# A change to a kernel

A Trainium2 kernel in Tile for eight cores. Each change is traced through the code before it is run; then its result is given, and at the end why.

## The inputs

From the reference program:

~~~python
kernel_name = 'mk_sandwich_d1_jaxref_r8_b0f2b5'
~~~

The reference program's inputs, by name, type and shape, before any split over the cores:

~~~text
L0_attn_x: bfloat16 [8, 256, 256]
L0_attn_Wq: bfloat16 [256, 256]
L0_attn_Wk: bfloat16 [256, 64]
L0_attn_Wv: bfloat16 [256, 64]
L0_attn_Wo: bfloat16 [256, 256]
L0_attn_b_out: bfloat16 [256]
L0_ffn_w_router: bfloat16 [8, 256]
L0_ffn_wg: bfloat16 [8, 640, 256]
L0_ffn_wu: bfloat16 [8, 640, 256]
L0_ffn_wd: bfloat16 [8, 256, 640]
L0_ffn_sg: bfloat16 [2, 640, 256]
L0_ffn_su: bfloat16 [2, 640, 256]
L0_ffn_sd: bfloat16 [2, 256, 640]
~~~

## The kernel

This version passes the check below.

~~~python
import numpy as np
import concourse.bass as bass
from concourse import mybir
F32 = mybir.dt.float32
BF = mybir.dt.bfloat16
H16 = mybir.dt.float16
ACT = mybir.ActivationFunctionType
ALU = mybir.AluOpType
AX = mybir.AxisListType
T, D, NH, NG, HD = 256, 256, 32, 8, 8
E, I = 8, 640
PMAX = 60000.0
HOLD = 15
FALLBACK = True
SCALE = 1.0 / np.sqrt(8.0)
NEG = -1.0e30
def input_shard_spec():
    return {"L0_attn_x": (("core_a", "core_b", "hbm"), None, None)}
def _consts():
    h = np.zeros((128, 1664), np.float32)
    h[:, 0:128] = np.eye(128)
    inv = 1.0 / 10000.0 ** (np.arange(0, HD, 2, dtype=np.float32) / HD)
    fr = np.outer(np.arange(T, dtype=np.float32), inv)
    p = np.arange(128)
    h[:, 128:128 + T] = np.cos(fr).T[p % 4]
    h[:, 128 + T:128 + 2 * T] = np.sin(fr).T[p % 4] * np.where(p % 8 < 4, -1.0, 1.0)[:, None]
    for k in range(4):
        h[:, 640 + 128 * k:768 + 128 * k] = ((p % 32) // 8 == k)[:, None]
        h[:, 1152 + 128 * k:1280 + 128 * k] = (p // 32 == k)[:, None]
    sel = np.zeros((128, 4, 128), np.float32)
    for j in range(4):
        for g in range(4):
            for d in range(8):
                sel[32 * g + 8 * j + d, j, 32 * g + d] = 1.0
    f = np.zeros((128, 142), np.float32)
    f[:, 0:128] = np.eye(128)
    for k in range(4):
        f[:, 128 + k] = (p % 32) // 8 == k
    f[:, 132] = p % 32 != 8
    f[:, 133] = -1.0 * (p % 32 == 8)
    for k in range(4):
        f[:, 134 + k] = p // 32 == k
    for tb in range(2):
        f[:, 138 + tb] = 1.0 / ((p + 128 * tb) * 2.0 ** -7 + 2.0 ** -14)
    b = np.zeros((128, 256), np.float32)
    b[:, 0:128] = np.where(p[None, :] > p[:, None], NEG, 0.0)
    b[:, 128:] = np.eye(128)
    return h, sel.reshape(128, 512), f, b
def kernel(tc, ins, outs):
    nc = tc.nc
    x_d = ins["L0_attn_x"]
    h_np, sel_np, f_np, b_np = _consts()
    import ml_dtypes
    ch_d = nc.inline_tensor(h_np.astype(np.float16), name="ch16")
    cs_d = nc.inline_tensor(sel_np.astype(np.float16), name="csel")
    cf_d = nc.inline_tensor(f_np, name="cf32")
    cb_d = nc.inline_tensor(b_np.astype(ml_dtypes.bfloat16), name="cbf")
    SYNC = mybir.DependencyInfo(mybir.DependencyClass.Sync, mybir.DependencyReason.DATA)
    with tc.sbuf_pool(name="w", bufs=1) as wp, tc.sbuf_pool(name="wk", bufs=3) as wk, \
            tc.psum_pool(name="ps", bufs=3) as ps:
        BUFS = {"s2": 3, "ms": 1, "pv": 1}
        def P(shape, dt, tag):
            return ps.tile(shape, dt, tag=tag, name=tag, bufs=BUFS[tag])
        def S2():
            return P([128, 2, 512], F32, "s2")
        MANUAL = {mybir.EngineType.PE, mybir.EngineType.Activation, mybir.EngineType.DVE, mybir.EngineType.Pool}
        msched = tc.manual_schedule(engines=MANUAL)
        msched.__enter__()
        res = wp.tile([128, 2, D + 2], BF, name="res")
        wz = wp.tile([128, 512], H16, name="wz")
        nc.vector.memset(wz[:], 0.0)
        wbank = P([128, 512], F32, "pv")
        def warm(n):
            for _ in range(n):
                nc.tensor.matmul(wbank[:], lhsT=wz[:, 0:128], rhs=wz[:], start=True, stop=True, skip_group_check=True)
        x_sb = wp.tile([128, 2, D], BF, name="x_sb")
        wq = wp.tile([128, 2, 256], BF, name="wq")
        wkk = wp.tile([128, 2, 64], BF, name="wkk")
        wv = wp.tile([128, 2, 64], BF, name="wv")
        ch = wp.tile([128, 640], H16, name="ch")
        cm = wp.tile([128, 2, 4, 128], H16, name="cm")
        cf = wp.tile([128, f_np.shape[1]], F32, name="cf")
        cb = wp.tile([128, 256], BF, name="cb")
        cs = wp.tile([128, 4, 128], H16, name="cs")
        wo = wp.tile([128, 2, 256], BF, name="wo")
        bo = wp.tile([1, 256], BF, name="bo")
        wr = wp.tile([8, 256], BF, name="wr")
        nc.sync.dma_start(out=x_sb[:, 0, :], in_=x_d[0, 0:128])
        nc.scalar.dma_start(out=wkk[:], in_=ins["L0_attn_Wk"].rearrange("(k p) c -> p k c", p=128))
        nc.sync.dma_start(out=wq[:], in_=ins["L0_attn_Wq"].rearrange("(k p) c -> p k c", p=128))
        nc.scalar.dma_start(out=ch[:], in_=ch_d[:, 0:640])
        nc.sync.dma_start(out=x_sb[:, 1, :], in_=x_d[0, 128:256])
        nc.scalar.dma_start(out=cm[:].rearrange("p a j t -> p (a j t)"), in_=ch_d[:, 640:1664])
        nc.sync.dma_start(out=wv[:], in_=ins["L0_attn_Wv"].rearrange("(k p) c -> p k c", p=128))
        def late_loads():
            nc.gpsimd.dma_start(out=wo[:], in_=ins["L0_attn_Wo"].rearrange("(k p) c -> p k c", p=128))
            nc.gpsimd.dma_start(out=bo[:], in_=ins["L0_attn_b_out"].rearrange("(o c) -> o c", o=1))
            nc.gpsimd.dma_start(out=cf[:], in_=cf_d[:, :])
            nc.gpsimd.dma_start(out=cb[:], in_=cb_d[:, :])
            nc.gpsimd.dma_start(out=wr[:], in_=ins["L0_ffn_w_router"][:, :])
            nc.gpsimd.dma_start(out=cs[:].rearrange("p j m -> p (j m)"), in_=cs_d[:, :])
        identh = ch[:, 0:128]
        cosT = ch[:, 128:128 + T]
        sinT = ch[:, 128 + T:128 + 2 * T]
        ident32 = cf[:, 0:128]
        lo = cf[:, 138:140]
        maskb = cb[:, 0:128]
        identb = cb[:, 128:256]
        nc.scalar.preload_act_table(ACT.Exp)
        nhalf = wp.tile([128, 2], F32, name="nhalf")
        nc.gpsimd.memset(nhalf[:], -0.5)
        econ = wp.tile([128, 8], F32, name="econ")
        nc.gpsimd.memset(econ[:], float(np.exp(1.0)))
        va = wp.tile([128, 2, NG, 9], H16, name="va")
        nc.gpsimd.memset(va[:, :, :, 8:9], 1.0)
        ones = wp.tile([1, 128], BF, name="ones")
        nc.gpsimd.memset(ones[:], 1.0)
        onec = wp.tile([128, 1], BF, name="onec")
        nc.gpsimd.memset(res[:, 1, D:D + 2], 0.0)
        nc.gpsimd.memset(onec[:], 1.0)
        rank = wp.tile([128, 8], F32, name="rank")
        for e in range(8):
            nc.gpsimd.memset(rank[:, e:e + 1], float(8 - e))
        warm(8)
        tri = wp.tile([128, 512], H16, name="tri")
        nc.gpsimd.memset(tri[:], 1.0)
        nc.gpsimd.affine_select(out=tri[:], in_=tri[:], pattern=[[0, 4], [1, 128]], compare_op=ALU.is_ge,
                                fill=0.0, base=0, channel_multiplier=-1)
        def ln_stats(src, name, keep=None):
            pool = wk if keep is None else wp
            mv = pool.tile([128, 2], F32, name=f"{name}mv{keep}")
            ve = pool.tile([128, 1], F32, name=f"{name}ve{keep}")
            rs = wk.tile([128, 1], F32, name=name + "rs")
            st = wk.tile([128, 6], F32, name=name + "st")
            first = nc.vector.bn_stats(out=st[:], in_=src)
            nc.vector.bn_aggr(out=mv[:], in_=st[:])
            nc.vector.tensor_scalar_add(out=ve[:], in0=mv[:, 1:2], scalar1=1e-5)
            nc.gpsimd.tensor_tensor(out=rs[:], in0=ve[:], in1=nhalf[:, 0:1], op=ALU.pow)
            if keep is not None:
                xmv[keep], xve[keep] = mv, ve
            return mv, rs, first
        xmv, xve = {}, {}
        wqk = wp.tile([128, 2, 2, 2, 256], BF, name="wqk")
        xnT = wp.tile([128, 2, T], H16, name="xnT")
        v1 = wq[:].rearrange("p k (h d) -> p k h d", d=8)
        kv = wkk[:].rearrange("p k (g d) -> p k g d", d=8)
        v2 = wqk[:, :, 1, 0, :].rearrange("p k (h d) -> p k h d", d=8)
        def ln1_apply(b, mv, rs):
            xn = wk.tile([128, D], H16, name="xn")
            nc.vector.tensor_scalar(out=xn[:], in0=x_sb[:, b, :], scalar1=mv[:, 0:1], scalar2=rs[:],
                                    op0=ALU.subtract, op1=ALU.mult)
            return xn
        def ln1_transpose(b, xn):
            tp = P([128, 2, 128], H16, "ms")
            for k in range(2):
                nc.tensor.transpose(tp[:, k, :], xn[:, 128 * k:128 * k + 128], identh)
            nc.scalar.copy(out=xnT[:, :, 128 * b:128 * b + 128], in_=tp[:])
        mv0, rs0, gate = ln_stats(x_sb[:, 0, :], "l1", 0)
        for k in range(2):
            wka = wqk[:, k, 0, 1, :].rearrange("p (g j d) -> p g j d", g=8, j=4)
            wkr = wqk[:, k, 1, 1, :].rearrange("p (g j d) -> p g j d", g=8, j=4)
            nc.vector.tensor_copy(out=wka, in_=kv[:, k].unsqueeze(2).broadcast_to([128, 8, 4, 8]))
            nc.gpsimd.tensor_copy(out=wkr[:, :, :, 0:4], in_=kv[:, k, :, 4:8].unsqueeze(2).broadcast_to([128, 8, 4, 4]))
            nc.gpsimd.tensor_copy(out=wkr[:, :, :, 4:8], in_=kv[:, k, :, 0:4].unsqueeze(2).broadcast_to([128, 8, 4, 4]))
        nc.scalar.copy(out=v2[:, :, :, 0:4], in_=v1[:, :, :, 4:8])
        nc.scalar.copy(out=v2[:, :, :, 4:8], in_=v1[:, :, :, 0:4])
        xn0 = ln1_apply(0, mv0, rs0)
        ln1_transpose(0, xn0)
        warm(1)
        mv1, rs1, _ = ln_stats(x_sb[:, 1, :], "l1", 1)
        xn1 = ln1_apply(1, mv1, rs1)
        late_loads()
        def tload(shape, name, src):
            t_ = wp.tile(shape, BF, name=name)
            i_ = nc.sync.dma_start_transpose(out=t_[:], in_=src)
            tc.add_manual_dep(i_.ins, gate.ins.name, SYNC, reason="weights after the first loads")
            return t_
        ffw = []
        for nm, e2 in [("s", 0)] + [("w", e) for e in range(4)]:
            g = tload([128, 2, 2 * I], f"{nm}g{e2}", ins[f"L0_ffn_{nm}g"][2 * e2:2 * e2 + 2].rearrange("e i h -> (e i) h"))
            u = tload([128, 2, 2 * I], f"{nm}u{e2}", ins[f"L0_ffn_{nm}u"][2 * e2:2 * e2 + 2].rearrange("e i h -> (e i) h"))
            d = tload([128, 5, 2 * D], f"{nm}d{e2}", ins[f"L0_ffn_{nm}d"][2 * e2:2 * e2 + 2].rearrange("e h i -> (e h) i"))
            ffw += [(g, u, d, 0), (g, u, d, 1)]
        qk = wp.tile([128, 2, 2, T], H16, name="qk")
        qbd = wp.tile([128, 2, 4, T], H16, name="qbd")
        kg = wp.tile([128, 2, 4, T], H16, name="kg")
        def project_pe(b):
            tsl = slice(128 * b, 128 * b + 128)
            pr = [P([128, 4, 128], F32, "pv"), S2()[:, 0, :].rearrange("p (a t) -> p a t", a=4)]
            for ar in (1, 0):
                for q in range(2):
                    for c in range(2):
                        for k in range(2):
                            w_ = wq[:, k, 128 * c:128 * c + 128] if (ar, q) == (0, 0) else wqk[:, k, ar, q, 128 * c:128 * c + 128]
                            nc.tensor.matmul(pr[ar][:, 2 * q + c, :], lhsT=w_, rhs=xnT[:, k, tsl], start=(k == 0), stop=(k == 1))
            return pr
        def rotary(b, pr):
            tsl = slice(128 * b, 128 * b + 128)
            r16 = wk.tile([128, 4, 128], H16, name="r16")
            nc.scalar.copy(out=r16[:], in_=pr[1])
            t1 = wk.tile([128, 4, 128], H16, name="t1")
            nc.vector.tensor_tensor(out=t1[:], in0=pr[0][:],
                                    in1=cosT[:, tsl].unsqueeze(1).broadcast_to([128, 4, 128]), op=ALU.mult)
            t2 = wk.tile([128, 4, 128], H16, name="t2")
            nc.vector.tensor_tensor(out=t2[:], in0=r16[:], in1=sinT[:, tsl].unsqueeze(1).broadcast_to([128, 4, 128]), op=ALU.mult)
            nc.vector.tensor_tensor(out=qk[:, :, :, tsl].rearrange("p q c t -> p (q c) t"), in0=t1[:], in1=t2[:], op=ALU.add)
            for hf in range(2):
                nc.vector.tensor_tensor(out=kg[:, hf, :, tsl], in0=qk[:, 1, hf, tsl].unsqueeze(1).broadcast_to([128, 4, 128]),
                                        in1=cm[:, 1], op=ALU.mult)
                nc.vector.tensor_tensor(out=qbd[:, hf, :, tsl], in0=qk[:, 0, hf, tsl].unsqueeze(1).broadcast_to([128, 4, 128]),
                                        in1=cm[:, 0], op=ALU.mult)
        def project_v():
            v = P([128, 2, 64], F32, "ms")
            for b in range(2):
                for k in range(2):
                    nc.tensor.matmul(v[:, b, :], lhsT=xnT[:, k, 128 * b:128 * b + 128], rhs=wv[:, k, :], start=(k == 0), stop=(k == 1))
            nc.scalar.copy(out=va[:, :, :, 0:8], in_=v[:].rearrange("p b (g d) -> p b g d", d=8))
        pr0 = project_pe(0)
        rotary(0, pr0)
        ln1_transpose(1, xn1)
        pr1 = project_pe(1)
        rotary(1, pr1)
        ctxT = wp.tile([128, 2, T], H16, name="ctxT")
        x1 = wp.tile([128, 2, D], F32, name="x1")
        xfT = wp.tile([128, 2, T], F32, name="xfT")
        xbT = wp.tile([128, 2, T], BF, name="xbT")
        every = wp.tile([128, 2, 8, D + 2], BF, name="every")
        okt = wp.tile([128, 2, NH], BF, name="okt")
        comb = wp.tile([128, 2, 8], F32, name="comb")
        sca = wp.tile([128, 2, 8], F32, name="sca")
        wrT = wp.tile([128, 2, 8], F32, name="wrT")
        acc = wp.tile([128, 2, D], F32, name="acc")
        jobs = [[(0, u // 4, u % 4, 0), (0, (u + 1) // 4, (u + 1) % 4, 0)] for u in range(0, 8, 2)]
        jobs += [[(1, u // 4, u % 4, 0), (1, u // 4, u % 4, 1)] for u in range(8)]
        pts, pvt = {}, {}
        def S(i):
            st = S2()
            for z, (tb, hf, gg, sb) in enumerate(jobs[i]):
                nc.tensor.matmul(st[:, z, :], lhsT=kg[:, hf, gg, 128 * sb:128 * sb + 128],
                                 rhs=qbd[:, hf, :, 128 * tb:128 * tb + 128], start=True, stop=True, skip_group_check=True)
            pt = wk.tile([128, 2, 512], H16, name="pt", bufs=6)
            nc.scalar.activation(out=pt[:], in_=st[:], func=ACT.Exp, scale=float(SCALE))
            z0 = 0 if tb == 0 else 1
            sel = pt[:, z0:2, :].rearrange("p z (j t) -> p (z j) t", j=4)
            if i in (1, 2, 3):
                sel = pt[:, 1, :].rearrange("p (j t) -> p j t", j=4)
                nc.vector.tensor_tensor(out=pt[:, 0, :], in0=pt[:, 0, :], in1=tri[:], op=ALU.mult)
                z0 = 1
            nc.gpsimd.affine_select(out=sel, in_=sel, pattern=[[0, 4 * (2 - z0)], [1, 128]], compare_op=ALU.is_ge,
                                    fill=0.0, base=0, channel_multiplier=-1)
            pts[i] = pt
        def fill(n):
            idle = S2()
            for _ in range(n):
                nc.tensor.matmul(idle[:, 0, :], lhsT=wz[:, 0:128], rhs=wz[:], start=True, stop=True, skip_group_check=True)
        def V(i):
            pt = pts[i]
            for z, (tb, hf, gg, sb) in enumerate(jobs[i]):
                if sb != tb:
                    continue
                if tb not in pvt:
                    pvt[tb] = P([128, NH, 9], F32, "pv")
                for j in range(4):
                    for s2 in range(tb + 1):
                        nc.tensor.matmul(pvt[tb][:, 16 * hf + 4 * gg + j, :], lhsT=pt[:, s2 if tb else z, 128 * j:128 * j + 128],
                                         rhs=va[:, s2, 4 * hf + gg, :], start=(s2 == 0), stop=(s2 == tb))
        def check(tb, rc):
            hi = wk.tile([128, NH], F32, name="hi")
            nc.vector.tensor_scalar(out=hi[:], in0=rc[:], scalar1=1.0 / PMAX, scalar2=None, op0=ALU.is_ge)
            nc.vector.scalar_tensor_tensor(out=okt[:, tb, :], in0=rc[:], scalar=lo[:, tb:tb + 1], in1=hi[:],
                                           op0=ALU.is_le, op1=ALU.mult)
        def post(tb, pv):
            tsl = slice(128 * tb, 128 * tb + 128)
            rc = wk.tile([128, NH], F32, name="rc")
            nc.vector.reciprocal(out=rc[:], in_=pv[:, :, 8])
            ctx = wk.tile([128, NH, 8], H16, name="ctx")
            nc.vector.tensor_tensor(out=ctx[:], in0=pv[:, :, 0:8], in1=rc[:].unsqueeze(2).broadcast_to([128, NH, 8]), op=ALU.mult)
            yield
            cp = P([128, 2, 128], H16, "ms")
            for k in range(2):
                nc.tensor.transpose(cp[:, k, :], ctx[:].rearrange("p h d -> p (h d)")[:, 128 * k:128 * k + 128], identh)
            nc.vector.tensor_copy(out=ctxT[:, :, tsl], in_=cp[:])
            yield
            ao = P([128, D], F32, "ms")
            nc.tensor.matmul(ao[:], lhsT=ones[:], rhs=bo[:], start=True, stop=False)
            for k in range(2):
                nc.tensor.matmul(ao[:], lhsT=ctxT[:, k, tsl], rhs=wo[:, k, :], start=False, stop=(k == 1))
            mv, rs, _ = ln_stats(ao[:], "l2")
            xa = wk.tile([128, D], F32, name="xa")
            sxa = wk.tile([128, 1], F32, name="sxa")
            nc.vector.scalar_tensor_tensor(out=xa[:], in0=ao[:], scalar=2.0 / D, in1=x_sb[:, tb, :], op0=ALU.mult, op1=ALU.mult,
                                           accum_out=sxa[:])
            mm = wk.tile([128, 1], F32, name="mm")
            nc.vector.scalar_tensor_tensor(out=mm[:], in0=mv[:, 0:1], scalar=-2.0, in1=xmv[tb][:, 0:1], op0=ALU.mult, op1=ALU.mult)
            cov2 = wk.tile([128, 1], F32, name="cov2")
            nc.vector.tensor_tensor(out=cov2[:], in0=sxa[:], in1=mm[:], op=ALU.add)
            yield
            t3 = wk.tile([128, 1], F32, name="t3")
            nc.vector.scalar_tensor_tensor(out=t3[:], in0=mv[:, 1:2], scalar=rs[:], in1=cov2[:], op0=ALU.mult, op1=ALU.add)
            v3 = wk.tile([128, 1], F32, name="v3")
            nc.vector.scalar_tensor_tensor(out=v3[:], in0=t3[:], scalar=rs[:], in1=xve[tb][:], op0=ALU.mult, op1=ALU.add)
            rs3 = wk.tile([128, 1], F32, name="rs3")
            nc.gpsimd.tensor_tensor(out=rs3[:], in0=v3[:], in1=nhalf[:, 0:1], op=ALU.pow)
            an = wk.tile([128, D], F32, name="an")
            nc.vector.tensor_scalar(out=an[:], in0=ao[:], scalar1=mv[:, 0:1], scalar2=rs[:], op0=ALU.subtract, op1=ALU.mult)
            nc.vector.tensor_tensor(out=x1[:, tb, :], in0=an[:], in1=x_sb[:, tb, :], op=ALU.add)
            yield
            xnf = wk.tile([128, D], F32, name="xnf")
            nc.vector.tensor_scalar(out=xnf[:], in0=x1[:, tb, :], scalar1=xmv[tb][:, 0:1], scalar2=rs3[:],
                                    op0=ALU.subtract, op1=ALU.mult)
            yield
            xl = S2()[:, 0, :]
            xp = xl[:, 0:256].rearrange("p (k t) -> p k t", k=2)
            for k in range(2):
                nc.tensor.transpose(xp[:, k, :], xnf[:, 128 * k:128 * k + 128], ident32)
            nc.vector.tensor_copy(out=xbT[:, :, tsl], in_=xp)
            nc.vector.tensor_copy(out=xfT[:, :, tsl], in_=xp)
            yield
            lg = xl[:, 256:264]
            for k in range(2):
                nc.tensor.matmul(lg, lhsT=xfT[:, k, tsl], rhs=wrT[:, k, :], start=(k == 0), stop=(k == 1))
            nl = wk.tile([128, 8], F32, name="nl")
            nc.vector.tensor_scalar_mul(out=nl[:], in0=lg, scalar1=-1.0)
            nc.gpsimd.tensor_tensor(out=sca[:, tb, :], in0=econ[:], in1=nl[:], op=ALU.pow)
            yield
            check(tb, rc)
        def router():
            sc = wk.tile([128, 2, 8], F32, name="sc")
            nc.vector.tensor_scalar_add(out=sc[:], in0=sca[:], scalar1=1.0)
            nc.vector.reciprocal(out=sc[:], in_=sc[:])
            cur = sc
            sels = []
            for r in range(2):
                mx = wk.tile([128, 2], F32, name="mx")
                nc.vector.reduce_max(out=mx[:], in_=cur[:], axis=AX.X)
                eq = wk.tile([128, 2, 8], F32, name="eq")
                nc.vector.tensor_tensor(out=eq[:], in0=cur[:], in1=mx[:].unsqueeze(2).broadcast_to([128, 2, 8]), op=ALU.is_equal)
                yield
                nc.vector.tensor_tensor(out=eq[:], in0=eq[:], in1=rank[:].unsqueeze(1).broadcast_to([128, 2, 8]), op=ALU.mult)
                k1 = wk.tile([128, 2], F32, name="k1")
                nc.vector.reduce_max(out=k1[:], in_=eq[:], axis=AX.X)
                oh = wk.tile([128, 2, 8], F32, name="oh")
                nc.vector.tensor_tensor(out=oh[:], in0=eq[:], in1=k1[:].unsqueeze(2).broadcast_to([128, 2, 8]), op=ALU.is_equal)
                sels.append((mx, oh))
                yield
                if r == 0:
                    cur = wk.tile([128, 2, 8], F32, name="cur2")
                    nc.vector.scalar_tensor_tensor(out=cur[:], in0=oh[:], scalar=-4.0, in1=sc[:], op0=ALU.mult, op1=ALU.add)
            tot = wk.tile([128, 2], F32, name="tot")
            nc.vector.tensor_tensor(out=tot[:], in0=sels[0][0][:], in1=sels[1][0][:], op=ALU.add)
            nc.vector.reciprocal(out=tot[:], in_=tot[:])
            sel = wk.tile([128, 2, 8], F32, name="sel")
            nc.vector.tensor_tensor(out=sel[:], in0=sels[0][1][:], in1=sels[1][1][:], op=ALU.add)
            yield
            nc.vector.tensor_tensor(out=sel[:], in0=sel[:], in1=sc[:], op=ALU.mult)
            nc.vector.tensor_tensor(out=comb[:], in0=sel[:], in1=tot[:].unsqueeze(2).broadcast_to([128, 2, 8]), op=ALU.mult)
        def step(g, n=1):
            for _ in range(n):
                next(g, None)
        ORDER = [(0, 0), (1, 0), (2, 0), (0, 1), (1, 1), (2, 1), (3, 0), (4, 0), (3, 1), (4, 1)]
        def ffn(order):
            act = {}
            chunks = [(tb, 2 * p + q, c) for p, tb in order for q in range(2) for c in range(5)]
            pend = []
            seen = []
            tails = []
            def down(tb, n):
                if n == 0:
                    return
                ns = (0, 1) if n == 1 else (n,)
                y = P([128, D], F32, "ms" if n > 1 and n % 2 else "pv")
                seen.append(n)
                for m in ns:
                    _, _, dT, q = ffw[m]
                    for c in range(5):
                        nc.tensor.matmul(y[:], lhsT=act[tb, m, c], rhs=dT[:, c, D * q:D * q + D],
                                         start=(m == ns[0] and c == 0), stop=(m == n and c == 4))
                if n == 1:
                    nc.vector.tensor_copy(out=acc[:, tb, :], in_=y[:])
                else:
                    nc.vector.scalar_tensor_tensor(out=acc[:, tb, :], in0=y[:], scalar=comb[:, tb, n - 2:n - 1],
                                                   in1=acc[:, tb, :], op0=ALU.mult, op1=ALU.add)
                if n == 9:
                    tails.append(final[0](tb))
            def gate_up(grp, s_, gu, m):
                a_ = wk.tile([128, 512], BF, name="act", bufs=20)
                nc.vector.tensor_tensor(out=a_[:, 0:m], in0=s_[:, 0:m], in1=gu[:, 1, 0:m], op=ALU.mult)
                for z, key in enumerate(grp):
                    act[key] = a_[:, 128 * z:128 * z + 128]
            prev = None
            for i in range(0, len(chunks), 4):
                gu = S2()
                grp = chunks[i:i + 4]
                for z, (tb, n, c) in enumerate(grp):
                    gT, uT, _, q = ffw[n]
                    for a, w in ((0, gT), (1, uT)):
                        for k in range(2):
                            nc.tensor.matmul(gu[:, a, 128 * z:128 * z + 128], lhsT=w[:, k, I * q + 128 * c:I * q + 128 * c + 128],
                                             rhs=xbT[:, k, 128 * tb:128 * tb + 128], start=(k == 0), stop=(k == 1))
                m = 128 * len(grp)
                s_ = wk.tile([128, 512], BF, name="silu")
                nc.scalar.activation(out=s_[:, 0:m], in_=gu[:, 0, 0:m], func=ACT.Silu)
                if prev:
                    gate_up(*prev)
                for t_ in tails:
                    step(t_)
                if pend and (i >= 4 * HOLD or i >= 24 and pend[0][1] < 2):
                    for _ in range(2 if len(pend) > 2 else 1):
                        down(*pend.pop(0))
                if prev:
                    for tb, n, c in prev[0]:
                        if c == 4:
                            pend.append((tb, n))
                prev = (grp, s_, gu, m)
                yield
            gate_up(*prev)
            for tb, n, c in prev[0]:
                if c == 4:
                    pend.append((tb, n))
            for key in pend:
                down(*key)
            for t_ in tails:
                for _ in t_:
                    pass
        final = [None]
        def exchange(every, res, f):
            with tc.collective(replica_groups=[list(range(8))], shared_outs=[every[:]], sems=2) as cc:
                def fin(tb):
                    mv, rs, _ = ln_stats(acc[:, tb, :], "l4")
                    yield
                    fn = wk.tile([128, D], F32, name="fn")
                    nc.vector.tensor_scalar(out=fn[:], in0=acc[:, tb, :], scalar1=mv[:, 0:1], scalar2=rs[:],
                                            op0=ALU.subtract, op1=ALU.mult)
                    nc.vector.tensor_tensor(out=res[:, tb, 0:D], in0=fn[:], in1=x1[:, tb, :], op=ALU.add)
                    cc.remote_dma_broadcast_einops(every[:, tb], res[:, tb, :], remote_sem=cc.sems[tb], repeat="R p f -> S p R f")
                    cc.wait_inc(cc.sems[tb], 16, acquire=[every[:, tb]])
                    nc.sync.dma_start(out=outs[0].rearrange("r (b p) d -> b p r d", p=128)[tb], in_=every[:, tb, :, 0:D])
                final[0] = fin
                for _ in f:
                    pass
        S(0)
        S(1)
        project_v()
        S(2)
        S(3)
        wrp = P([128, 2, 8], BF, "ms")
        for k in range(2):
            nc.tensor.transpose(wrp[:, k, :], wr[:, 128 * k:128 * k + 128], identb[0:8, 0:8])
        nc.vector.tensor_copy(out=wrT[:], in_=wrp[:])
        S(4)
        V(0)
        S(5)
        V(1)
        S(6)
        V(2)
        S(7)
        V(3)
        p0 = post(0, pvt[0])
        step(p0)
        S(8)
        step(p0)
        V(4)
        step(p0)
        S(9)
        V(5)
        step(p0)
        S(10)
        V(6)
        S(11)
        V(7)
        fill(2)
        V(8)
        fill(2)
        V(9)
        step(p0, 2)
        V(10)
        V(11)
        p1 = post(1, pvt[1])
        f = ffn(ORDER)
        ro = router()
        for n0, n1, nr in [(0, 1, 0), (1, 1, 0), (0, 1, 0), (0, 1, 0), (0, 1, 0), (1, 1, 0), (0, 0, 0), (0, 1, 0), (0, 1, 0),
                           (0, 0, 1), (0, 0, 1), (0, 0, 1), (0, 0, 1), (0, 0, 1), (0, 0, 1)]:
            step(p1, n1)
            step(f)
            step(p0, n0)
            step(ro, nr)
        okf = wp.tile([128, 1], F32, name="okf")
        nc.vector.reduce_sum(out=okf[:], in_=okt[:].rearrange("p a b -> p (a b)"), axis=AX.X)
        nc.vector.tensor_scalar(out=res[:, 0, D:D + 2], in0=okf[:].broadcast_to([128, 2]), scalar1=float(2 * NH), scalar2=None,
                                op0=ALU.not_equal)
        exchange(every, res, f)
        anyb = wp.tile([128, 1], BF, name="anyb")
        nc.vector.reduce_max(out=anyb[:], in_=every[:, 0, :, D], axis=AX.X)
        okp = P([1, 1], F32, "ms")
        nc.tensor.matmul(okp[:], lhsT=anyb[:], rhs=onec[:], start=True, stop=True)
        bad = wp.tile([1, 1], mybir.dt.int32, name="bad")
        nc.vector.tensor_copy(out=bad[:], in_=okp[:])
        msched.__exit__(None, None, None)
        def safe_attention(tb, kaug, pv):
            tsl = slice(128 * tb, 128 * tb + 128)
            nj = 4 if tb == 0 else 2
            for hf in range(2):
                mt = wp.tile([128, 4, 128], BF, name=f"m{tb}{hf}")
                nc.gpsimd.memset(mt[:], 0.0)
                for gg in range(4):
                    rows = slice(32 * gg, 32 * gg + 32)
                    for j0 in range(0, 4, nj):
                        s_ = S2()[:, 0, :].rearrange("p (j s) -> p j s", j=nj)
                        nc.tensor.matmul(s_[:, :, 128 * tb:128 * tb + 128], lhsT=identb,
                                         rhs=maskb.unsqueeze(1).broadcast_to([128, nj, 128]),
                                         start=True, stop=True, skip_group_check=True)
                        for jj in range(nj):
                            nc.tensor.matmul(s_[:, jj, :], lhsT=qbd[rows, hf, j0 + jj, tsl], rhs=qk[rows, 1, hf, 0:512 // nj],
                                             start=False, stop=True, skip_group_check=True)
                        nc.vector.reduce_max(out=mt[:, j0:j0 + nj, 32 * gg + 8], in_=s_, axis=AX.X)
                rp = P([128, 4, 128], F32, "ms")
                for j in range(4):
                    nc.tensor.matmul(rp[:, j, :], lhsT=cs[:, j, :], rhs=qk[:, 0, hf, tsl], start=True, stop=False)
                    nc.tensor.matmul(rp[:, j, :], lhsT=mt[:, j, :], rhs=identb, start=False, stop=True)
                qa = wk.tile([128, 4, 128], H16, name="qa")
                nc.scalar.copy(out=qa[:], in_=rp[:])
                for gg in range(4):
                    rows = slice(32 * gg, 32 * gg + 32)
                    pts = []
                    for sb in range(tb + 1):
                        st = S2()
                        nc.tensor.matmul(st[:, 0, :], lhsT=kaug[rows, hf, 128 * sb:128 * sb + 128], rhs=qa[rows],
                                         start=True, stop=True)
                        pt = wk.tile([128, 4, 128], H16, name="spt", bufs=6)
                        nc.scalar.activation(out=pt[:], in_=st[:, 0, :].rearrange("p (j t) -> p j t", j=4), func=ACT.Exp, scale=float(SCALE))
                        if sb == tb:
                            nc.gpsimd.affine_select(out=pt[:], in_=pt[:], pattern=[[0, 4], [1, 128]], compare_op=ALU.is_ge,
                                                    fill=0.0, base=0, channel_multiplier=-1)
                        pts.append(pt)
                    for j in range(4):
                        h = 16 * hf + 4 * gg + j
                        for sb in range(tb + 1):
                            nc.tensor.matmul(pv[:, h, :], lhsT=pts[sb][:, j, :], rhs=va[:, sb, 4 * hf + gg, :],
                                             start=(sb == 0), stop=(sb == tb))
        if FALLBACK:
            unsafe = nc.values_load(bad[0:1, 0:1], min_val=0, max_val=128)
            with tc.If(unsafe > 0, preferred_fallthrough_block=False, name="unsafe"):
                kaug = wp.tile([128, 2, T], H16, name="kaug")
                nc.vector.tensor_scalar(out=kaug[:], in0=qk[:, 1], scalar1=cf[:, 132:133], scalar2=cf[:, 133:134],
                                        op0=ALU.mult, op1=ALU.add)
                for tb in range(2):
                    pv = P([128, NH, 9], F32, "pv")
                    safe_attention(tb, kaug, pv)
                    for _ in post(tb, pv):
                        pass
                res2 = wp.tile([128, 2, D + 2], BF, name="res2")
                nc.vector.memset(res2[:, :, D:D + 2], 0.0)
                every2 = wp.tile([128, 2, 8, D + 2], BF, name="every2")
                for _ in router():
                    pass
                exchange(every2, res2, ffn(ORDER))
~~~

## The check

Each version is built for the chip and then run in the instruction-level simulator with its race detector on. The run must end, and the outputs must be finite and agree with the reference within bounds. A version can fail by a data race, a semaphore race, a deadlock, NaN or inf, wrong values, a read of memory that it has not written, or a refusal by the build. The simulator fills memory that was never written with NaN and refuses most reads of bytes that still belong to an earlier tile. Tile gives a tile its slot at its first write; tiles of one tag take their slots in the order in which the code first writes them, while other ready work may be reordered; a deadlock over slots is found when the kernel is built. The race detector takes semaphore waits and drains, with what follows from them, as order. Queue order serves between TensorE's matmuls and transposes, except in the row-tile case below; on another engine it does not order a compute instruction's write after an earlier compute instruction's read, whatever the distance. It also counts as data races, when nothing orders them, two engines on one PSUM bank and 32-partition quadrant, reads included; two matmuls from different row tiles of one tiling mode into one bank and quadrant; and two Pool instructions in which different Q7 cores both read or both write the same 16 partitions, the cores being counted from each operand's start partition. A wait on an engine's compute instruction covers its earlier compute instructions. Most reads of SBUF or PSUM bytes last written under another tensor's name are refused, padding included.

## Change 1, to the kernel above

~~~diff
--- before.py
+++ after.py
@@ -109,6 +109,8 @@
         nc.scalar.preload_act_table(ACT.Exp)
         nhalf = wp.tile([128, 2], F32, name="nhalf")
         nc.gpsimd.memset(nhalf[:], -0.5)
+        eps = wp.tile([128, 1], F32, name="eps")
+        nc.gpsimd.memset(eps[:], 1e-5)
         econ = wp.tile([128, 8], F32, name="econ")
         nc.gpsimd.memset(econ[:], float(np.exp(1.0)))
         va = wp.tile([128, 2, NG, 9], H16, name="va")
@@ -187,28 +189,30 @@
         def project_pe(b):
             tsl = slice(128 * b, 128 * b + 128)
             pr = [P([128, 4, 128], F32, "pv"), S2()[:, 0, :].rearrange("p (a t) -> p a t", a=4)]
-            for ar in (1, 0):
-                for q in range(2):
-                    for c in range(2):
+            for c in range(2):
+                for ar in (1, 0):
+                    for q in range(2):
                         for k in range(2):
                             w_ = wq[:, k, 128 * c:128 * c + 128] if (ar, q) == (0, 0) else wqk[:, k, ar, q, 128 * c:128 * c + 128]
-                            nc.tensor.matmul(pr[ar][:, 2 * q + c, :], lhsT=w_, rhs=xnT[:, k, tsl], start=(k == 0), stop=(k == 1))
+                            nc.tensor.matmul(pr[ar][:, 2 * c + q, :], lhsT=w_, rhs=xnT[:, k, tsl], start=(k == 0), stop=(k == 1))
             return pr
-        def rotary(b, pr):
+        def rotary(b, pr, hf):
             tsl = slice(128 * b, 128 * b + 128)
-            r16 = wk.tile([128, 4, 128], H16, name="r16")
-            nc.scalar.copy(out=r16[:], in_=pr[1])
-            t1 = wk.tile([128, 4, 128], H16, name="t1")
-            nc.vector.tensor_tensor(out=t1[:], in0=pr[0][:],
-                                    in1=cosT[:, tsl].unsqueeze(1).broadcast_to([128, 4, 128]), op=ALU.mult)
-            t2 = wk.tile([128, 4, 128], H16, name="t2")
-            nc.vector.tensor_tensor(out=t2[:], in0=r16[:], in1=sinT[:, tsl].unsqueeze(1).broadcast_to([128, 4, 128]), op=ALU.mult)
-            nc.vector.tensor_tensor(out=qk[:, :, :, tsl].rearrange("p q c t -> p (q c) t"), in0=t1[:], in1=t2[:], op=ALU.add)
-            for hf in range(2):
-                nc.vector.tensor_tensor(out=kg[:, hf, :, tsl], in0=qk[:, 1, hf, tsl].unsqueeze(1).broadcast_to([128, 4, 128]),
-                                        in1=cm[:, 1], op=ALU.mult)
-                nc.vector.tensor_tensor(out=qbd[:, hf, :, tsl], in0=qk[:, 0, hf, tsl].unsqueeze(1).broadcast_to([128, 4, 128]),
-                                        in1=cm[:, 0], op=ALU.mult)
+            r16 = wk.tile([128, 2, 128], H16, name="r16")
+            nc.scalar.copy(out=r16[:], in_=pr[1][:, 2 * hf:2 * hf + 2, :])
+            t1 = wk.tile([128, 2, 128], H16, name="t1")
+            nc.vector.tensor_tensor(out=t1[:], in0=pr[0][:, 2 * hf:2 * hf + 2, :],
+                                    in1=cosT[:, tsl].unsqueeze(1).broadcast_to([128, 2, 128]), op=ALU.mult)
+            t2 = wk.tile([128, 2, 128], H16, name="t2")
+            nc.vector.tensor_tensor(out=t2[:], in0=r16[:], in1=sinT[:, tsl].unsqueeze(1).broadcast_to([128, 2, 128]), op=ALU.mult)
+            nc.vector.tensor_tensor(out=qk[:, :, hf, tsl], in0=t1[:], in1=t2[:], op=ALU.add)
+            for g2 in range(2):
+                nc.vector.tensor_tensor(out=kg[:, hf, 2 * g2:2 * g2 + 2, tsl],
+                                        in0=qk[:, 1, hf, tsl].unsqueeze(1).broadcast_to([128, 2, 128]),
+                                        in1=cm[:, 1, 2 * g2:2 * g2 + 2], op=ALU.mult)
+                if g2 == 0:
+                    nc.vector.tensor_tensor(out=qbd[:, hf, :, tsl], in0=qk[:, 0, hf, tsl].unsqueeze(1).broadcast_to([128, 4, 128]),
+                                            in1=cm[:, 0], op=ALU.mult)
         def project_v():
             v = P([128, 2, 64], F32, "ms")
             for b in range(2):
@@ -216,10 +220,10 @@
                     nc.tensor.matmul(v[:, b, :], lhsT=xnT[:, k, 128 * b:128 * b + 128], rhs=wv[:, k, :], start=(k == 0), stop=(k == 1))
             nc.scalar.copy(out=va[:, :, :, 0:8], in_=v[:].rearrange("p b (g d) -> p b g d", d=8))
         pr0 = project_pe(0)
-        rotary(0, pr0)
+        rotary(0, pr0, 0)
+        rotary(0, pr0, 1)
         ln1_transpose(1, xn1)
         pr1 = project_pe(1)
-        rotary(1, pr1)
         ctxT = wp.tile([128, 2, T], H16, name="ctxT")
         x1 = wp.tile([128, 2, D], F32, name="x1")
         xfT = wp.tile([128, 2, T], F32, name="xfT")
@@ -304,19 +308,18 @@
             an = wk.tile([128, D], F32, name="an")
             nc.vector.tensor_scalar(out=an[:], in0=ao[:], scalar1=mv[:, 0:1], scalar2=rs[:], op0=ALU.subtract, op1=ALU.mult)
             nc.vector.tensor_tensor(out=x1[:, tb, :], in0=an[:], in1=x_sb[:, tb, :], op=ALU.add)
-            yield
             xnf = wk.tile([128, D], F32, name="xnf")
             nc.vector.tensor_scalar(out=xnf[:], in0=x1[:, tb, :], scalar1=xmv[tb][:, 0:1], scalar2=rs3[:],
                                     op0=ALU.subtract, op1=ALU.mult)
             yield
-            xl = S2()[:, 0, :]
-            xp = xl[:, 0:256].rearrange("p (k t) -> p k t", k=2)
+            xp = S2()[:, 0, 0:256] if tb == 0 else P([128, 256], F32, "ms")[:]
+            xp = xp.rearrange("p (k t) -> p k t", k=2)
             for k in range(2):
                 nc.tensor.transpose(xp[:, k, :], xnf[:, 128 * k:128 * k + 128], ident32)
             nc.vector.tensor_copy(out=xbT[:, :, tsl], in_=xp)
-            nc.vector.tensor_copy(out=xfT[:, :, tsl], in_=xp)
-            yield
-            lg = xl[:, 256:264]
+            nc.scalar.copy(out=xfT[:, :, tsl], in_=xp)
+            yield
+            lg = P([128, 8], F32, "pv")[:]
             for k in range(2):
                 nc.tensor.matmul(lg, lhsT=xfT[:, k, tsl], rhs=wrT[:, k, :], start=(k == 0), stop=(k == 1))
             nl = wk.tile([128, 8], F32, name="nl")
@@ -388,9 +391,9 @@
                 for z, key in enumerate(grp):
                     act[key] = a_[:, 128 * z:128 * z + 128]
             prev = None
-            for i in range(0, len(chunks), 4):
+            for i in list(range(0, len(chunks) - 4, 4)) + [len(chunks) - 4, len(chunks) - 2]:
                 gu = S2()
-                grp = chunks[i:i + 4]
+                grp = chunks[i:i + (4 if i < len(chunks) - 4 else 2)]
                 for z, (tb, n, c) in enumerate(grp):
                     gT, uT, _, q = ffw[n]
                     for a, w in ((0, gT), (1, uT)):
@@ -413,6 +416,7 @@
                             pend.append((tb, n))
                 prev = (grp, s_, gu, m)
                 yield
+            nc.scalar.preload_act_table(ACT.Sqrt)
             gate_up(*prev)
             for tb, n, c in prev[0]:
                 if c == 4:
@@ -426,7 +430,16 @@
         def exchange(every, res, f):
             with tc.collective(replica_groups=[list(range(8))], shared_outs=[every[:]], sems=2) as cc:
                 def fin(tb):
-                    mv, rs, _ = ln_stats(acc[:, tb, :], "l4")
+                    if tb == 0:
+                        mv, rs, _ = ln_stats(acc[:, tb, :], "l4")
+                    else:
+                        mv = wk.tile([128, 2], F32, name="l4mv")
+                        rs = wk.tile([128, 1], F32, name="l4sd")
+                        st = wk.tile([128, 6], F32, name="l4st")
+                        nc.vector.bn_stats(out=st[:], in_=acc[:, tb, :])
+                        nc.vector.bn_aggr(out=mv[:], in_=st[:])
+                        nc.scalar.activation(out=rs[:], in_=mv[:, 1:2], func=ACT.Sqrt, bias=eps[:])
+                        nc.vector.reciprocal(out=rs[:], in_=rs[:])
                     yield
                     fn = wk.tile([128, D], F32, name="fn")
                     nc.vector.tensor_scalar(out=fn[:], in0=acc[:, tb, :], scalar1=mv[:, 0:1], scalar2=rs[:],
@@ -439,7 +452,9 @@
                 for _ in f:
                     pass
         S(0)
+        rotary(1, pr1, 0)
         S(1)
+        rotary(1, pr1, 1)
         project_v()
         S(2)
         S(3)
@@ -472,17 +487,17 @@
         V(8)
         fill(2)
         V(9)
-        step(p0, 2)
+        step(p0)
         V(10)
         V(11)
         p1 = post(1, pvt[1])
         f = ffn(ORDER)
         ro = router()
-        for n0, n1, nr in [(0, 1, 0), (1, 1, 0), (0, 1, 0), (0, 1, 0), (0, 1, 0), (1, 1, 0), (0, 0, 0), (0, 1, 0), (0, 1, 0),
-                           (0, 0, 1), (0, 0, 1), (0, 0, 1), (0, 0, 1), (0, 0, 1), (0, 0, 1)]:
+        for n1, n0, nr in [(1, 0, 0), (1, 0, 0), (1, 0, 0), (0, 1, 0), (1, 0, 0), (0, 0, 0), (1, 0, 0), (0, 1, 0), (1, 0, 0),
+                           (0, 0, 1), (0, 0, 1), (0, 0, 1), (1, 0, 1), (0, 0, 1), (0, 0, 1)]:
             step(p1, n1)
+            step(p0, n0)
             step(f)
-            step(p0, n0)
             step(ro, nr)
         okf = wp.tile([128, 1], F32, name="okf")
         nc.vector.reduce_sum(out=okf[:], in_=okt[:].rearrange("p a b -> p (a b)"), axis=AX.X)
~~~

### Trace

1. The diff, in order.
 - `eps`: a new `wp` tile, [128,1] F32, set by a Pool memset.
 - `project_pe`: `c` becomes the outer loop and the output index becomes `2 * c + q`; tags `pv` and `s2`.
 - `rotary`: takes `hf`; `r16`, `t1`, `t2` shrink to [128,2,128]; the `kg` writes are split by `g2`.
 - `rotary(1, ...)` moves after `S(0)` and `S(1)`.
 - `post`: one yield is removed; `xp` for tb 1 moves to `ms`; `xfT` is copied by ScalarE; `lg` moves to `pv`.
 - `ffn`: the last group of four becomes two groups of two; a Sqrt table preload is added.
 - `fin(1)`: Sqrt and reciprocal replace the Pool pow; new tags `l4mv` and `l4sd`.
 - The step schedule is rewritten.

2. Projection indices. With c=0 the outputs are 0 (q=0) and 1 (q=1); with c=1 they are 2 and 3. `rotary` reads `2 * hf:2 * hf + 2`, which is (q0, q1) for c=hf, and writes `qk[:, :, hf, tsl]`, whose shape [128,2,128] runs over q. So `qk[:, 1, hf]` is still K, and `safe_attention` keeps its layout. Each group k=0, k=1 closes before the next `start`, so a cleared bit in the bank costs no open sum. The indices hold.

3. Does `rotary(0, pr0, 0)` read a bank that PE is still filling with c=1? All sixteen matmuls are traced before `rotary`. Tile serializes same-bank accesses of two engines within a tensor, so the copy waits for every earlier write to that bank. `pr[0]` (`pv`) and `pr[1]` (bank 0 of an `s2` slot) are different banks, so the ACT and DVE readers do not meet.

4. Writers of `kg` and `qbd`. `S(0)` and `S(1)` use hf 0, tb 0, gg 0..3. `rotary(0,pr0,0)` writes `kg` gg 0..1, `qbd` gg 0..3, then `kg` gg 2..3. `S(2)` and `S(3)` use hf 1, from `rotary(0,pr0,1)`. `S(4)` is the first with tb 1 and is written after both rotaries of block 1. No read comes before its write.

5. Slots of `s2` (three, two banks each; with `ms` and `pv` that makes 8 banks). pr0 takes A, pr1 B, `S(0)` C. `S(1)` needs A, freed by the r16 copies of block 0. `S(2)` needs C, freed by exp(0), which stands before it. Could the engines close a cycle? ACT runs exp(0), r16(1,0), exp(1), r16(1,1). exp(0) needs PE `S(0)`, which needs the DVE work of `rotary(0)`, all earlier. PE does `project_pe(1)` before `S(0)`, and its `pv` slot is freed by the last `t1` of block 0. There is no cycle.

6. Stages of `post` now: 1 rc/ctx, 2 cp, 3 ao, 4 x1 and xnf, 5 xp, 6 lg, 7 check. p0 runs 1 to 5 before `p1` is created: `step(p0)` after V(3), S(8), V(4), V(5), V(9). In the loop, p1 runs 1, 2, 3 in trips 1 to 3, p0 stage 6 in trip 4, p1 stage 4 in trip 5, p1 stage 5 in trip 7, p0 stage 7 in trip 8, p1 stage 6 in trip 9, p1 stage 7 in trip 13. The router takes its six steps in trips 10 to 15, after both `sca` writes, and `okt` is complete before `okf`.

7. `pv` has one slot; is it requested while held? Order: pvt[0], read in p0 stage 1; pvt[1], first written in V(4), read in p1 stage 1 (trip 1); lg of tb 0 in trip 4; `down(0,1)` in trip 7; lg of tb 1 in trip 9. Trip 7 is i=24: `pend` then holds (0,0),(0,1),(0,2),(0,3), two are popped, the first returns at `if n == 0`, the second takes `pv` and is copied to `acc`. At i=28 to 56 `pend[0][1]` is 2, so no down runs. Every holder is read in code before the next one's first write.

8. `ms` has one slot. ao of tb 0 is last read in stage 4; cp of tb 1 comes in trip 2, ao of tb 1 in trip 3, last read by `an` in trip 5, xp of tb 1 in trip 7. The `down` calls on `ms`, those with odd n above 1, start at i=60. This closes.

9. `xbT` is copied from `xp` by DVE and `xfT` by ACT, both from one bank. The Trainium skill's PSUM page says even two reads on one bank and quadrant collide. Is there an order? Both go through one tile view, and Tile's bank tracker serializes any same-bank pair of two engines within a tensor, with no exception for reads. So the ACT copy waits for the DVE copy. The ACT operand is fp32 PSUM to fp32 SBUF, legal. For tb 1 the [128,256] F32 tile is 1 KiB, inside one bank.

10. Merged stage 4: DVE's `xnf` waits for Pool's `rs3`. For p0, Pool first does the affine select of S(9), which needs exp(9) and PE `S(9)`. `S(9)` needs an `s2` slot freed by ACT, and its `pt` slot is that of job 3, released by V(3), already earlier on PE. None of these needs a DVE instruction after `xnf`. No cycle.

11. Does `xbT` of tb 1 exist in time? Its first chunk is index 30, in group 28..31, which is trip 8; it is written in trip 7. For tb 0 it is written before `f` starts.

12. Tail groups. There are 100 chunks: i = 0..92 by four, then 96 (96, 97) and 98 (98, 99); none is lost or repeated. The `act` tiles number 26 on 20 slots: group 25 reuses the slot of group 5 (chunks 20..23, n=4), whose down is popped at i=64. Group 20 reuses that of group 0, freed at i=24. Pops: two per step from i=60 to 80, one each from 84 to 98, which leaves (1,9) for the end loop, after `gate_up(*prev)`. The down of (1,8) at i=98 uses chunks 90..94, gated already. tb 0's n=9 (index 79) is popped at i=88, when `final[0]` is set, and its tail runs at i=92 and 96.

13. `fin(1)`. `eps` is written once by Pool under its own name, before use. `Sqrt` takes `mv[:, 1:2]` with scale 1 and bias `eps[:]`, giving sqrt(var + 1e-5); the reciprocal on DVE gives the factor that `pow` gave. The ScalarE page names a pointer bias as legal, and advises Sqrt with VectorE's reciprocal over Rsqrt. Its measured error of tens of ULP in fp32 is far under the BF16 rounding of `res`. Tag `l4st` has one shape in both branches; `l4mv` and `l4sd` are new.

14. `preload_act_table(ACT.Sqrt)` sits after the last Silu in the manual order, the same call as for Exp. A later Silu or Exp in the fallback gets its own load, since the skill states that the back end puts one before each activation that needs it. SBUF shrinks, as three [128,4,128] tags halve at three slots each and the additions are a few small tiles.

15. Fallback: `post` takes `lg` from `pv` after `pv` was read in stage 1, so its single slot is free. `xp` of tb 1 follows ao on `ms`, whose last read is `an`. This closes.

16. Weighing. No step ended in a fault. The riskiest access is the ACT read of `xp` beside the DVE read, closed by Tile's serializing of same-bank pairs; next is `lg` on the single `pv` slot, closed by the trip order in step 7. The forecast is a pass.

Verdict before the run: it passes the check (chance of passing: 86 in 100).

### Result

The version passed the check.

## Why change 1 passed

A near version read memory that it had not written, or went out of bounds:

~~~text
concourse.bass_interp.WorkerFailure: Worker process crashed during simulation: 1 (exit code 1), 2 (exit code 1), 3 (exit code 1), 4 (exit code 1), 5 (exit code 1), 6 (exit code 1), 7 (exit code 1), 8 (exit code 1)
Worker 1 raised RuntimeError: Attempt to read data for sbuf tensor comb_302 (id: 70) accessed memory that's uninitialized
(The other workers' errors are in this exception's `raised`, and on stderr.)
~~~

From that version to this one:

~~~diff
--- before.py
+++ after.py
@@ -440,8 +440,9 @@
                         nc.vector.bn_aggr(out=mv[:], in_=st[:])
                         nc.scalar.activation(out=rs[:], in_=mv[:, 1:2], func=ACT.Sqrt, bias=eps[:])
+                        nc.vector.reciprocal(out=rs[:], in_=rs[:])
                     yield
                     fn = wk.tile([128, D], F32, name="fn")
                     nc.vector.tensor_scalar(out=fn[:], in0=acc[:, tb, :], scalar1=mv[:, 0:1], scalar2=rs[:],
-                                            op0=ALU.subtract, op1=ALU.mult if tb == 0 else ALU.divide)
+                                            op0=ALU.subtract, op1=ALU.mult)
                     nc.vector.tensor_tensor(out=res[:, tb, 0:D], in0=fn[:], in1=x1[:, tb, :], op=ALU.add)
                     cc.remote_dma_broadcast_einops(every[:, tb], res[:, tb, :], remote_sem=cc.sems[tb], repeat="R p f -> S p R f")
@@ -494,5 +495,5 @@
         ro = router()
         for n1, n0, nr in [(1, 0, 0), (1, 0, 0), (1, 0, 0), (0, 1, 0), (1, 0, 0), (0, 0, 0), (1, 0, 0), (0, 1, 0), (1, 0, 0),
-                           (1, 0, 0), (0, 0, 1), (0, 0, 1), (0, 0, 1), (0, 0, 1), (0, 0, 1)]:
+                           (0, 0, 1), (0, 0, 1), (0, 0, 1), (1, 0, 1), (0, 0, 1), (0, 0, 1)]:
             step(p1, n1)
             step(p0, n0)
~~~

The place that the near version breaks is the rewritten step schedule. `router()` has five yields: two in each of two rounds, then one before the last two multiplies. Only a sixth advance of `ro` writes `comb`, and the main path never drains `ro` afterwards.

The passing table has `nr` 1 in trips 10 to 15, six in all. Trip 9 runs stage 6 of `p1`, which writes the second half of `sca`, so the router starts with both halves. `comb` is written in trip 15. Its first reader is `scalar=comb[:, tb, n - 2:n - 1]` in `down` for n of 2 or more, at i=60, the sixteenth trip of `f`, inside `exchange`.

The near version's table has `(1, 0, 0)` in trip 10, so the router gets five steps and stops at its fifth yield. `comb` has no writer before the expert sums, and the message names `comb_302` as uninitialized. The passing table moves the seventh `p1` step to trip 13 and gives trip 10 to the router.

The other differing lines, `ALU.divide` against a reciprocal, are not what this message concerns; their own effect is not run. The deciding rule, that a generator writes only what its steps reach, comes from the code; the message confirms the unwritten read.

On a chip. No chip run of this version is shown, and a pass in the simulator leaves that open.

The trace in hindsight. The forecast was right. Step 6 decided it: "The router takes its six steps in trips 10 to 15, after both `sca` writes" recounts as true, and that is the count the near version missed. It did not name `comb` or its reader, and step 16 ranked other accesses as riskier.

Step 4 mislabels one axis: the four parts of `qbd` run over `j`, the heads of a group, as `qbd[rows, hf, j0 + jj, tsl]` shows, and not over `gg`. Its order of writes and reads holds all the same. The stages, pops and slot reuse of steps 6, 7, 8 and 12 recount as written.

The result settles, in the simulator, the doubts about ACT and DVE on `xp`'s bank (step 9), `lg` on the one `pv` slot (step 7) and Sqrt with a reciprocal (step 13). Step 15's fallback path is not shown to have run.

To carry over. When a change re-tables how often hand-stepped generators advance, count each generator's yields plus one against its steps, and check that its last segment's writes come before their first reader.
